# A change to a kernel

A Trainium2 kernel in Tile for eight cores. Each change is traced through the code before it is run; then its result is given, and at the end why.

## The inputs

From the reference program:

~~~python
kernel_name = 'mk_seq_preln_d1_jaxref_r8_60642f'
_drawn_inputs = setup_float32
def setup_float32(seed: int=0):
    np.random.seed(seed)
    _w = jnp.asarray
    def _L0_attn_setup():
        import jax, jax.numpy as jnp
        import numpy as np
        COSINE_SIM_SCALE = 8.0
        LN_EPS = 1e-05
        HEADS = 8
        def _l2norm(t, eps=1e-12):
            return t * jax.lax.rsqrt(jnp.sum(t * t, axis=-1, keepdims=True) + eps)
        key = jax.random.key(0)
        k1, k2, k3 = jax.random.split(key, 3)
        b, n, dim = (2, 256, 128)
        inner = 64
        return {'x': jax.random.normal(k1, (b, n, dim), dtype=jnp.float32), 'ln_w': jnp.ones((dim,), dtype=jnp.float32), 'ln_b': jnp.zeros((dim,), dtype=jnp.float32), 'w_qkv': jax.random.normal(k2, (dim, 3 * inner), dtype=jnp.float32) * 0.02, 'w_out': jax.random.normal(k3, (inner, dim), dtype=jnp.float32) * 0.02}
    _L0_attn_in = _L0_attn_setup()
    def _L0_ffn_setup():
        import jax, jax.numpy as jnp
        import numpy as np
        D, H, O, E, TOPK = (128, 512, 128, 8, 2)
        B, S = (4, 128)
        key = jax.random.key(0)
        ks = jax.random.split(key, 12)
        std = 0.02
        return {'hidden_states': jax.random.normal(ks[0], (B, S, D), dtype=jnp.float32), 'norm_weight': jnp.ones((D,), dtype=jnp.float32), 'router_w': jax.random.normal(ks[1], (E, D), dtype=jnp.float32) * std, 'sw1': jax.random.normal(ks[2], (D, H), dtype=jnp.float32) * (1.0 / np.sqrt(D)), 'sb1': jnp.zeros((H,), dtype=jnp.float32), 'sw2': jax.random.normal(ks[3], (H, O), dtype=jnp.float32) * (1.0 / np.sqrt(H)), 'sb2': jnp.zeros((O,), dtype=jnp.float32), 'ew1': jax.random.normal(ks[4], (E, D, H), dtype=jnp.float32) * (1.0 / np.sqrt(D)), 'eb1': jnp.zeros((E, H), dtype=jnp.float32), 'ew2': jax.random.normal(ks[5], (E, H, O), dtype=jnp.float32) * (1.0 / np.sqrt(H)), 'eb2': jnp.zeros((E, O), dtype=jnp.float32)}
    _L0_ffn_in = _L0_ffn_setup()
    _d = {'L0_attn_x': _L0_attn_in['x'], 'L0_attn_ln_w': _L0_attn_in['ln_w'], 'L0_attn_ln_b': _L0_attn_in['ln_b'], 'L0_attn_w_qkv': _L0_attn_in['w_qkv'], 'L0_attn_w_out': _L0_attn_in['w_out'], 'L0_ffn_norm_weight': _L0_ffn_in['norm_weight'], 'L0_ffn_router_w': _L0_ffn_in['router_w'], 'L0_ffn_sw1': _L0_ffn_in['sw1'], 'L0_ffn_sb1': _L0_ffn_in['sb1'], 'L0_ffn_sw2': _L0_ffn_in['sw2'], 'L0_ffn_sb2': _L0_ffn_in['sb2'], 'L0_ffn_ew1': _L0_ffn_in['ew1'], 'L0_ffn_eb1': _L0_ffn_in['eb1'], 'L0_ffn_ew2': _L0_ffn_in['ew2'], 'L0_ffn_eb2': _L0_ffn_in['eb2']}
    _x0 = _d['L0_attn_x']
    _d['L0_attn_x'] = jax.random.normal(jax.random.fold_in(jax.random.key(0), 1), (32, 256, 128), dtype=_x0.dtype)
    del _x0
    return _d
def setup_float32(seed=0):
    import zlib
    import numpy as np
    out = dict(_drawn_inputs(seed))
    spreads = {'L0_attn_ln_w': (1.0, 0.2),
     'L0_attn_ln_b': (0.0, 0.277),
     'L0_ffn_norm_weight': (1.0, 0.2),
     'L0_ffn_sb1': (0.0, 0.1),
     'L0_ffn_sb2': (0.0, 0.1),
     'L0_ffn_eb1': (0.0, 0.1),
     'L0_ffn_eb2': (0.0, 0.1)}
    factors = {}
    for name, (base, spread) in spreads.items():
        noise = np.random.default_rng([zlib.crc32(name.encode()), seed]).standard_normal(out[name].shape)
        drawn = base * np.exp(spread * noise) if base else spread * noise
        out[name] = jnp.asarray(drawn.astype(out[name].dtype))
    for name, factor in factors.items():
        out[name] = (out[name] * factor).astype(out[name].dtype)
    return out
def setup_inputs():
    return {k: jnp.asarray(v).astype(jnp.bfloat16) for k, v in setup_float32(0).items()}
~~~

## The kernel

This version passes the check below.

~~~python
from concourse import mybir
import concourse.bass as bass
from concourse.masks import make_identity
ACT = mybir.ActivationFunctionType
ALU = mybir.AluOpType
AX = mybir.AxisListType
F32 = mybir.dt.float32
BF = mybir.dt.bfloat16
LIMIT = 1.5
def input_shard_spec():
    return {"L0_attn_x": (("core_a", "core_b", "hbm"), None, None)}
class Buf:
    def __init__(self, make=None, ring=None):
        self.make, self.ring = make, ring
        self.writers, self.readers = [], []
        self.t = None
        self.before = None
class Op:
    __slots__ = ("ready", "opts", "deps", "bufs", "new", "prio", "lat", "start", "end", "eng", "fn", "order")
class Plan:
    def __init__(self):
        self.ops, self.free, self.ring_log, self.dma_free = [], {}, {}, 0.0
        self.slots = {}
    def op(self, opts, prio, r=(), w=(), after=(), lat=0.2, order=()):
        o = Op()
        o.opts, o.prio, o.lat, o.start, o.ready = opts, prio, lat, None, 0.0
        deps = set(after)
        o.new = []
        for b in r:
            deps.update(b.writers)
        for b in w:
            deps.update(b.readers)
            if not b.writers and b.make is not None:
                o.new.append(b)
        for b in r:
            b.readers.append(o)
        for b in w:
            b.writers.append(o)
        o.deps, o.bufs, o.order = deps, list(r) + list(w), list(order)
        self.ops.append(o)
        return o
    def run(self, t0, floor=None):
        todo, self.ops = self.ops, []
        for k in (floor or {}):
            self.free[k] = max(self.free.get(k, t0), floor[k])
        waiting = list(todo)
        order = []
        while waiting:
            cand = []
            for o in waiting:
                est = t0
                ok = all(d.start is not None for d in o.order)
                if not ok:
                    continue
                for d in o.deps:
                    if d.start is None:
                        ok = False
                        break
                    est = max(est, d.end + d.lat, d.ready)
                if not ok:
                    continue
                for b in o.new:
                    if b.ring is None:
                        continue
                    log = self.ring_log.setdefault(b.ring, [])
                    n = self.slots[b.ring]
                    if len(log) >= n:
                        for u in log[-n].writers + log[-n].readers:
                            if u.start is None:
                                ok = False
                                break
                            est = max(est, u.end + 0.2)
                    if not ok:
                        break
                if not ok:
                    continue
                best = None
                for eng, dur, fn in o.opts:
                    s = max([est] + [self.free.get(e, t0) for e in eng])
                    if best is None or s + dur < best[0] - 1e-9:
                        best = (s + dur, s, eng, dur, fn)
                cand.append((best, o))
            assert cand, "plan is stuck"
            first = min(cand, key=lambda c: (c[0][1], c[1].prio))
            (_, s0, e0, d0, _), _ = first
            pick = first
            for c in cand:
                if set(c[0][2]) & set(e0) and c[1].prio < pick[1].prio and c[0][1] <= s0 + 0.3 * d0:
                    pick = c
            (end, s, eng, dur, fn), o = pick
            o.start, o.end, o.eng, o.fn = s, end, eng, fn
            for e in eng:
                self.free[e] = end
            for b in o.new:
                if b.ring is not None:
                    self.ring_log[b.ring].append(b)
            waiting.remove(o)
            order.append(o)
            for b in o.new:
                b.t = b.make()
            fn()
        return max(o.end for o in order)
def kernel(tc, ins, outs):
    nc = tc.nc
    out = outs[0]
    x_d = ins["L0_attn_x"]
    P, D, H, E, NB = 128, 128, 512, 8, 4
    NE = E + 1
    EPS = 1e-5
    import contextlib
    with contextlib.ExitStack() as st:
        cp = st.enter_context(tc.sbuf_pool(name="const", bufs=1))
        hp = st.enter_context(tc.sbuf_pool(name="hid", bufs=5))
        fb = st.enter_context(tc.sbuf_pool(name="fall", bufs=2))
        dp = st.enter_context(tc.tile_pool(name="dram", bufs=NB, space=bass.MemoryType.DRAM))
        pools = {"s": (st.enter_context(tc.psum_pool(name="ps_s", bufs=2)), 2),
                 "a": (st.enter_context(tc.psum_pool(name="ps_a", bufs=2)), 2),
                 "h": (st.enter_context(tc.psum_pool(name="ps_h", bufs=3)), 3),
                 "y": (st.enter_context(tc.psum_pool(name="ps_y", bufs=1)), 1)}
        pl = Plan()
        for k, (_, n) in pools.items():
            pl.slots[k] = n
        pl.slots["hid"] = 5
        uid = [0]
        def sb(shape, dt, nm):
            uid[0] += 1
            nm = f"{nm}_{uid[0]}"
            return Buf(lambda: cp.tile(shape, dt, name=nm))
        def ps(shape, dt, nm, tag):
            pool = pools[tag][0]
            return Buf(lambda: pool.tile(shape, dt, name=nm, tag=tag), ring=tag)
        def mm(cols, n=1, ghz=1.95):
            return n * max(cols / ghz / 1e3, 0.03)
        x_sb = cp.tile([P, NB, 2, D], BF, name="x_sb")
        rowa = cp.tile([2, D], BF, name="rowa")
        rowb = cp.tile([1 + E, D], BF, name="rowb")
        wqkv = cp.tile([D, 192], BF, name="wqkv")
        w1r = cp.tile([D, NE, H], BF, name="w1r")
        w2 = cp.tile([P, NE, 4, D], BF, name="w2")
        wout = cp.tile([P, D], BF, name="wout")
        b2 = cp.tile([P, D], BF, name="b2")
        ident = cp.tile([P, P], BF, name="ident")
        X = [Buf() for _ in range(NB)]
        LNR, WQ, NWR, W1S, W2S, WO, B2, ID, KON, MASK, SEL = (Buf() for _ in range(11))
        W1R = [Buf() for _ in range(NE)]
        dma_t, hw_t = [0.0], [0.7]
        def load(eng, dst, src, us, w):
            hw_t[0] += 0.37
            start = max(dma_t[0], hw_t[0])
            dma_t[0] = start + us
            e = nc.sync if eng == "S" else nc.scalar
            def go():
                e.dma_start(out=dst, in_=src)
            o = pl.op([(eng, 0.37 if eng == "S" else 0.73, go)], 0, w=w)
            o.ready = start + us + 0.95
            return o
        load("S", x_sb[:, 0, :, :], x_d[0, :, :].rearrange("(t p) d -> p t d", p=P), 0.37, [X[0]])
        load("A", rowa[0:1, :], ins["L0_attn_ln_w"][:].unsqueeze(0), 0.0, [LNR])
        load("A", rowa[1:2, :], ins["L0_attn_ln_b"][:].unsqueeze(0), 0.0, [LNR])
        pl.op([("A", 1.3, lambda: nc.scalar.preload_act_table_set("natural_log_exp_and_others"))], 0)
        load("S", x_sb[:, 1, :, :], x_d[1, :, :].rearrange("(t p) d -> p t d", p=P), 0.37, [X[1]])
        load("S", wqkv[:], ins["L0_attn_w_qkv"][:, :], 0.27, [WQ])
        for b in range(2, NB):
            load("S", x_sb[:, b, :, :], x_d[b, :, :].rearrange("(t p) d -> p t d", p=P), 0.37, [X[b]])
        load("S", rowb[E:E + 1, :], ins["L0_ffn_norm_weight"][:].unsqueeze(0), 0.0, [NWR])
        load("S", w1r[:, 0, :], ins["L0_ffn_sw1"][:, :], 0.37, [W1R[0]])
        load("S", rowb[0:E, :], ins["L0_ffn_router_w"][:, :], 0.0, [NWR])
        for e in range(0, E, 2):
            load("S", w1r[:, 1 + e:3 + e, :], ins["L0_ffn_ew1"][e:e + 2, :, :].rearrange("e d h -> d e h"), 0.8, W1R[1 + e:3 + e])
        ZW = Buf()
        def zero_pads():
            nc.gpsimd.memset(wout[:], 0.0)
            nc.gpsimd.memset(b2[:], 0.0)
        pl.op([("G", 0.35, lambda: make_identity(nc, ident[:]))], 0, w=[ID])
        pl.op([("G", 0.3, zero_pads)], 0, w=[ZW])
        o = load("S", wout[0:64, :], ins["L0_attn_w_out"][:, :], 0.1, [WO])
        o.deps.update(ZW.writers)
        load("S", w2[:, 0, :, :], ins["L0_ffn_sw2"][:, :].rearrange("(c p) o -> p c o", c=4), 0.73, [W2S])
        for e in range(0, E, 4):
            load("S", w2[:, 1 + e:5 + e, :, :].rearrange("p e c o -> p (e c) o"), ins["L0_ffn_ew2"][e:e + 4, :, :].rearrange("e (c p) o -> p (e c) o", c=4), 2.9, [W2S])
        o = load("S", b2[0:E, :], ins["L0_ffn_eb2"][:, :], 0.0, [B2])
        o.deps.update(ZW.writers)
        o = load("S", b2[E:E + 1, :], ins["L0_ffn_sb2"][:].unsqueeze(0), 0.0, [B2])
        o.deps.update(ZW.writers)
        epsc = cp.tile([P, 3], F32, name="epsc")
        id0 = cp.tile([P, 1], F32, name="id0")
        onesf = cp.tile([P, 1], F32, name="onesf")
        maskf = cp.tile([P, P], F32, name="maskf")
        sel = cp.tile([E, E, P], BF, name="sel")
        def consts():
            nc.gpsimd.memset(epsc[:, 0:1], EPS * EPS)
            nc.gpsimd.memset(epsc[:, 1:2], 1e-12)
            nc.gpsimd.memset(epsc[:, 2:3], 1e-8 * EPS)
            nc.gpsimd.memset(onesf[:], 1.0)
            nc.gpsimd.tensor_copy(out=id0[:], in_=ident[:, 0:1])
        pl.op([("G", 0.3, consts)], 0, w=[KON], r=[ID])
        qkp, vaug, combp, onp, p16, m16, vh = [], [], [], [], [], [], []
        for i in range(NB):
            qkp.append(cp.tile([P, 2, 2, 8, 32], BF, name=f"qkp{i}"))
            vaug.append(cp.tile([P, 2, 8, 9], BF, name=f"vaug{i}"))
            combp.append(cp.tile([P, 2, P], BF, name=f"combp{i}"))
            onp.append(cp.tile([P, 2, P], BF, name=f"onp{i}"))
            p16.append(cp.tile([P, 2, 16], F32, name=f"p16{i}"))
            m16.append(cp.tile([P, 2, 8], F32, name=f"m16{i}"))
            vh.append(cp.tile([P, 2, D], BF, name=f"vh{i}"))
        ZQ = [Buf() for _ in range(NB)]
        ZO = [Buf() for _ in range(NB)]
        def zero_q(eng, i):
            eng.memset(qkp[i][:], 0.0)
            eng.memset(qkp[i][:, :, 0, :, 8:9], -1.0)
            eng.memset(qkp[i][:, :, 1, :, 8:9], 1.0)
            eng.memset(vaug[i][:, :, :, 8:9], 1.0)
        def zero_o(i):
            nc.gpsimd.memset(onp[i][:], 0.0)
            nc.gpsimd.memset(p16[i][:], 0.0)
            nc.gpsimd.memset(m16[i][:], 0.0)
            nc.gpsimd.memset(vh[i][:, :, 0:1], 1.0)
            nc.gpsimd.memset(combp[i][:], 0.0)
            nc.gpsimd.memset(combp[i][:, :, E:E + 1], 1.0)
        def mask():
            nc.gpsimd.memset(maskf[:], 0.0)
            nc.gpsimd.affine_select(out=maskf[:], in_=maskf[:], pattern=[[-1, P]], compare_op=ALU.is_ge, fill=-1e30, base=0,
                                    channel_multiplier=1)
        for i in range(NB):
            if i < 3:
                pl.op([("D", 0.65, lambda i=i: zero_q(nc.vector, i))], 1, w=[ZQ[i]])
            else:
                pl.op([("G", 1.1, lambda i=i: zero_q(nc.gpsimd, i))], 1, w=[ZQ[i]])
        for i in range(NB):
            pl.op([("G", 0.75, lambda i=i: zero_o(i))], 22 + 16 * i, w=[ZO[i]])
        pl.op([("G", 0.5, mask)], 3, w=[MASK])
        pl.op([("G", 1.0, lambda: nc.gpsimd.tensor_copy(out=sel[:], in_=ident[0:E, 0:E].unsqueeze(2).to_broadcast([E, E, P])))],
              23, w=[SEL], r=[ID])
        lncol = cp.tile([P, 2], F32, name="lncol")
        nrcol = cp.tile([P, 1 + E], F32, name="nrcol")
        cT = cp.tile([P, P], BF, name="cT")
        cTf = cp.tile([P, P], F32, name="cTf")
        rhl = cp.tile([P, 2, E], BF, name="rhl")
        wor = cp.tile([P, 2, E], BF, name="wor")
        woT = cp.tile([P, P], BF, name="woT")
        w1 = cp.tile([D, NE, 4, P], BF, name="w1")
        LN, NR, CT, CTF, RHL, WOR, WOT = (Buf() for _ in range(7))
        W1, W1Z = [Buf() for _ in range(NE)], [Buf() for _ in range(NE)]
        v = ps([P, 2], BF, "lnps", "a")
        pl.op([("T", 0.1, lambda v=v: nc.tensor.transpose(v.t[:], rowa[:], ident[0:2, 0:2]))], 5, r=[LNR, ID], w=[v])
        pl.op([("D", 0.08, lambda v=v: nc.vector.tensor_copy(out=lncol[:], in_=v.t[:]))], 5, r=[v], w=[LN])
        v = ps([P, 10], BF, "nrps", "h")
        pl.op([("T", 0.1, lambda v=v: nc.tensor.transpose(v.t[:, 0:1 + E], rowb[:], ident[0:1 + E, 0:1 + E]))], 39, r=[NWR, ID], w=[v])
        pl.op([("D", 0.08, lambda v=v: nc.vector.tensor_copy(out=nrcol[:], in_=v.t[:, 0:1 + E]))], 39, r=[v], w=[NR])
        nwc = nrcol[:, E:E + 1]
        pl.op([("D", 0.16, lambda: nc.vector.tensor_scalar(cT[:], ident[:], id0[:], nwc, ALU.subtract, ALU.mult))], 39, r=[NR, KON, ID], w=[CT])
        def split(src, dst):
            nc.vector.tensor_scalar(dst[:, 0, :], src[:], -1.0, None, ALU.mult)
            nc.vector.scalar_tensor_tensor(dst[:, 1, :], src[:], -1.0, dst[:, 0, :], ALU.mult, ALU.subtract)
        def split_pos(src, dst):
            nc.vector.tensor_copy(out=dst[:, 0, :], in_=src[:])
            nc.vector.tensor_tensor(dst[:, 1, :], src[:], dst[:, 0, :], ALU.subtract)
        def router():
            pl.op([("D", 0.2, lambda: nc.vector.tensor_scalar(cTf[:], ident[:], -1.0 / D, nwc, ALU.add, ALU.mult))], 36, r=[NR], w=[CTF])
            v = ps([P, E], F32, "rC_ps", "h")
            pl.op([("T", 0.3, lambda v=v: nc.tensor.matmul(v.t[:], cTf[:], nrcol[:, 0:E], start=True, stop=True))], 36, r=[CTF], w=[v])
            pl.op([("D", 0.4, lambda v=v: split(v.t, rhl))], 36, r=[v], w=[RHL])
            v = ps([P, P], BF, "woT_ps", "h")
            pl.op([("T", 0.1, lambda v=v: nc.tensor.transpose(v.t[:], wout[:], ident[:]))], 36, r=[WO, ID], w=[v])
            pl.op([("D", 0.15, lambda v=v: nc.vector.tensor_copy(out=woT[:], in_=v.t[:]))], 36, r=[v], w=[WOT])
            v = ps([P, E], F32, "wor_ps", "h")
            def wor_mm(v):
                nc.tensor.matmul(v.t[:], woT[:], rhl[:, 0, :], start=True, stop=False)
                nc.tensor.matmul(v.t[:], woT[:], rhl[:, 1, :], start=False, stop=True)
            pl.op([("T", 0.3, lambda v=v: wor_mm(v))], 36, r=[WOT, RHL], w=[v])
            pl.op([("D", 0.4, lambda v=v: split_pos(v.t, wor))], 36, r=[v], w=[WOR])
        def prep(e, prio):
            v = ps([P, H], F32, "w1ps", "h")
            def go():
                nc.tensor.matmul(v.t[:], cT[:], w1r[:, e, :], start=True, stop=True)
            pl.op([("T", 0.45, go)], prio, r=[CT, W1R[e]], w=[v])
            pl.op([("A", 0.48, lambda: nc.scalar.copy(w1[:, e, :, :], v.t[:].rearrange("d (c p) -> d c p", c=4)))],
                  prio, r=[v], w=[W1Z[e]])
        def biases():
            pl.op([("S", 0.37, lambda: nc.sync.dma_start(out=w1[0:1, 0, :, :].rearrange("o c p -> o (c p)"),
                                                        in_=ins["L0_ffn_sb1"][:].unsqueeze(0)))], 41, r=[W1Z[0]], w=[W1[0]], lat=2.1)
            pl.op([("S", 0.37, lambda: nc.sync.dma_start(out=w1[0:1, 1:NE, :, :].rearrange("o e c p -> o (e c p)"),
                                                        in_=ins["L0_ffn_eb1"][:, :].rearrange("e h -> (e h)").unsqueeze(0)))],
                  41, r=W1Z[1:], w=W1[1:], lat=2.1)
        ssa = cp.tile([P, NB, 32], F32, name="ssa")
        rka = cp.tile([P, NB, 32], F32, name="rka")
        every = cp.tile([P, NB + 1, 8, 2 * D], BF, name="every")
        QK = [Buf() for _ in range(NB)]
        VA = [Buf() for _ in range(NB)]
        RK = [Buf() for _ in range(NB)]
        XRT = [sb([P, 256], BF, "xrT") for _ in range(NB)]
        def attn1(b, pr):
            mv, rs1, xn, xT, sq = sb([P, 2, 2], F32, "mv"), sb([P, 2], F32, "rs1"), sb([P, 2, D], BF, "xn"), \
                sb([P, 2, P], BF, "xT"), sb([P, 2, P], F32, "sq")
            st6 = cp.tile([P, 2, 6], F32, name=f"st6_{b}")
            S6 = [Buf(), Buf()]
            for t in range(2):
                pl.op([("D", 0.2, lambda t=t: nc.vector.bn_stats(st6[:, t, :], x_sb[:, b, t, :]))], pr, r=[X[b]], w=[S6[t]], lat=0.13)
            for t in range(2):
                pl.op([("D", 0.08, lambda t=t: nc.vector.bn_aggr(mv.t[:, t, :], st6[:, t, :]))], pr, r=[S6[t]], w=[mv])
            LNV = sb([P, 2], F32, "lnv")
            pl.op([("A", 0.19, lambda: nc.scalar.activation(LNV.t[:], mv.t[:, :, 1], ACT.Ln, bias=epsc[:, 0:1], scale=1.0 + EPS))],
                  pr, r=[mv, KON], w=[LNV])
            pl.op([("A", 0.1, lambda: nc.scalar.activation(rs1.t[:], LNV.t[:], ACT.Exp, scale=-0.5))], pr, r=[LNV], w=[rs1])
            XN = [Buf(), Buf()]
            xn.writers = []
            for t in range(2):
                def go(eng, t=t):
                    eng.tensor_scalar(xn.t[:, t, :], x_sb[:, b, t, :], mv.t[:, t, 0:1], rs1.t[:, t:t + 1], ALU.subtract, ALU.mult)
                pl.op([("D", 0.22, lambda go=go: go(nc.vector)), ("G", 0.76, lambda go=go: go(nc.gpsimd))], pr, r=[rs1], w=[xn])
            tag = "a" if b < 2 else "h"
            xps = ps([P, 2, P], BF, "xT_ps", tag)
            def tr():
                for t in range(2):
                    nc.tensor.transpose(xps.t[:, t, :], xn.t[:, t, :], ident[:])
            pl.op([("T", 0.22, tr)], pr, r=[xn, ID], w=[xps])
            pl.op([("A", 0.45, lambda: nc.scalar.activation(xT.t[:], xps.t[:], ACT.Identity, bias=lncol[:, 1:2], scale=lncol[:, 0:1])),
                   ("D", 0.32, lambda: nc.vector.tensor_scalar(xT.t[:], xps.t[:], lncol[:, 0:1], lncol[:, 1:2], ALU.mult, ALU.add))],
                  pr, r=[xps, LN], w=[xT])
            qps = ps([P, 2, 192], F32, "qkv_ps", tag)
            def proj():
                for t in range(2):
                    nc.tensor.matmul(qps.t[:, t, :], xT.t[:, t, :], wqkv[:], start=True, stop=True)
            pl.op([("T", 0.32, proj)], pr, r=[xT, WQ], w=[qps])
            pl.op([("A", 0.26, lambda: nc.scalar.activation(sq.t[:], qps.t[:, :, 0:128], ACT.Square))], pr, r=[qps], w=[sq])
            pl.op([("D", 0.34, lambda: nc.vector.tensor_reduce(ssa[:, b, :], sq.t[:].rearrange("p t (g d) -> p (t g) d", d=8),
                                                              AX.X, ALU.add))], pr, r=[sq], w=[RK[b]])
            SS = Buf()
            SS.writers = list(RK[b].writers)
            LK = sb([P, 32], F32, "lk")
            pl.op([("A", 0.21, lambda: nc.scalar.activation(LK.t[:], ssa[:, b, :], ACT.Ln, bias=epsc[:, 1:2]))], pr, r=[SS, KON], w=[LK])
            pl.op([("A", 0.12, lambda: nc.scalar.activation(rka[:, b, :], LK.t[:], ACT.Exp, scale=-0.5))], pr, r=[LK], w=[RK[b]])
            pl.op([("A", 0.16, lambda: nc.scalar.copy(vaug[b][:, :, :, 0:8], qps.t[:, :, 128:192].rearrange("p t (h d) -> p t h d", d=8)))],
                  pr + 0.5, r=[qps, ZQ[b]], w=[VA[b]])
            for t in range(2):
                pl.op([("D", 0.2, lambda t=t: nc.vector.tensor_tensor(
                    qkp[b][:, t, :, :, 0:8].rearrange("p q h d -> p (q h) d"),
                    qps.t[:, t, 0:128].rearrange("p (g d) -> p g d", d=8),
                    rka[:, b, t * 16:(t + 1) * 16].unsqueeze(2).to_broadcast([P, 16, 8]), ALU.mult))], pr, r=[qps, RK[b], ZQ[b]], w=[QK[b]])
        def rawx(b, pr):
            v = ps([P, 2, P], BF, "xr_ps", "h")
            def tr():
                for t in range(2):
                    nc.tensor.transpose(v.t[:, t, :], x_sb[:, b, t, :], ident[:])
            pl.op([("T", 0.22, tr)], pr, r=[X[b], ID], w=[v], order=QK[max(b, 1)].writers)
            pl.op([("A", 0.27, lambda: nc.scalar.copy(XRT[b].t[:], v.t[:].rearrange("p t f -> p (t f)"))),
                   ("D", 0.2, lambda: nc.vector.tensor_copy(out=XRT[b].t[:], in_=v.t[:].rearrange("p t f -> p (t f)")))],
                  pr, r=[v], w=[XRT[b]])
        def qk_transposes(b, dst):
            for g in range(2):
                for q in range(2):
                    for t in range(2):
                        nc.tensor.transpose(dst[:, q, g, t * 128:(t + 1) * 128],
                                            qkp[b][:, t, q, g * 4:(g + 1) * 4, :].rearrange("p h d -> p (h d)"), ident[:])
        def row_max(batches):
            for b in batches:
                qT_ps = pools["y"][0].tile([P, 2, 2, 256], BF, name="qTm_ps", tag="y")
                qk_transposes(b, qT_ps)
                qT = fb.tile([P, 2, 2, 256], BF, name="qTm")
                nc.vector.tensor_copy(out=qT[:], in_=qT_ps[:])
                for t in range(2):
                    for r in range(4):
                        sm = pools["y"][0].tile([P, 2, 256], F32, name="sm", tag="y")
                        for g in range(2):
                            nc.tensor.matmul(sm[:, g, 0:128 * (t + 1)], qT[32 * r:32 * r + 32, 0, g, t * 128:(t + 1) * 128],
                                             qT[32 * r:32 * r + 32, 1, g, 0:128 * (t + 1)],
                                             start=True, stop=True, tile_position=(32 * r, 0))
                        sx = fb.tile([P, 2, 256], F32, name="sx")
                        if t:
                            nc.vector.tensor_copy(out=sx[:, :, 0:128], in_=sm[:, :, 0:128])
                        nc.vector.tensor_tensor(sx[:, :, t * 128:(t + 1) * 128], sm[:, :, t * 128:(t + 1) * 128],
                                                maskf[:].unsqueeze(1).to_broadcast([P, 2, 128]), ALU.add)
                        m = fb.tile([P, 2], F32, name="mx")
                        nc.vector.tensor_reduce(m[:], sx[:, :, 0:128 * (t + 1)], AX.X, ALU.max)
                        for g in range(2):
                            nc.vector.tensor_scalar(qkp[b][:, t, 0, 4 * g + r, 8:9], m[:, g:g + 1], -1.0, -1.0, ALU.mult, ALU.add)
        def check(batches, pr):
            n, b0 = len(batches), batches[0]
            okc, ok1 = cp.tile([P, n], F32, name=f"okc{b0}"), cp.tile([P, n], F32, name=f"ok1{b0}")
            flag = cp.tile([1, 1], mybir.dt.int32, name=f"flag{b0}")
            OK, OK1, FL = Buf(), Buf(), Buf()
            def either(dur, go):
                return [("D", dur, lambda: go(nc.vector)), ("G", dur + 0.11, lambda: go(nc.gpsimd))]
            for i, b in enumerate(batches):
                n2, n3 = sb([P, 32], F32, "n2"), sb([P, 32], F32, "n3")
                pl.op(either(0.1, lambda e, b=b, n2=n2: e.tensor_tensor(n2.t[:], ssa[:, b, :], rka[:, b, :], ALU.mult)), pr, r=[RK[b]], w=[n2])
                pl.op(either(0.1, lambda e, b=b, n2=n2, n3=n3: e.tensor_tensor(n3.t[:], n2.t[:], rka[:, b, :], ALU.mult)),
                      pr, r=[RK[b], n2], w=[n3])
                pl.op([("D", 0.1, lambda i=i, n3=n3: nc.vector.tensor_reduce(okc[:, i:i + 1], n3.t[:], AX.X, ALU.max))], pr, r=[n3], w=[OK], lat=0.13)
            pl.op([("D", 0.07, lambda: nc.vector.tensor_scalar(ok1[:], okc[:], LIMIT, None, ALU.is_le))], pr, r=[OK], w=[OK1])
            v = ps([1, 1], F32, "cnt_ps", "h")
            def count():
                for i in range(n):
                    nc.tensor.matmul(v.t[:], ok1[:, i:i + 1], onesf[:], start=(i == 0), stop=(i == n - 1))
            pl.op([("T", 0.06 * n, count)], pr, r=[OK1, KON], w=[v])
            pl.op([("D", 0.08, lambda: nc.vector.tensor_copy(out=flag[:], in_=v.t[:]))], pr, r=[v], w=[FL], lat=0.1)
            def branch():
                ok = nc.values_load(flag[0:1, 0:1], engines=[mybir.EngineType.PE, mybir.EngineType.DVE], min_val=0, max_val=n * P)
                with tc.If(ok < n * P):
                    row_max(batches)
            pl.op([("TD", 1.1, branch)], pr, r=[FL, MASK, ID] + [QK[b] for b in batches], w=[SAFE[b] for b in batches])
        SAFE = [Buf() for _ in range(NB)]
        S = [dict() for _ in range(NB)]
        def attn2(b, pr):
            s = S[b]
            qps = ps([P, 2, 2, 256], BF, "qT_ps", "a")
            qT = sb([P, 2, 2, 256], BF, "qT")
            pl.op([("T", 0.6, lambda: qk_transposes(b, qps.t))], pr, r=[QK[b], SAFE[b], ID], w=[qps])
            for q in range(2):
                pl.op([("D", 0.33, lambda q=q: nc.vector.tensor_copy(out=qT.t[:, q, :, :], in_=qps.t[:, q, :, :])),
                       ("A", 0.48, lambda q=q: nc.scalar.copy(qT.t[:, q, :, :], qps.t[:, q, :, :]))], pr, r=[qps], w=[qT])
            pT0 = cp.tile([P, 4, 2, 256], BF, name=f"pT0_{b}")
            pT1 = cp.tile([P, 4, 2, 128], BF, name=f"pT1_{b}")
            P0, P1 = [Buf(), Buf()], [Buf(), Buf()]
            M0, M1 = [Buf(), Buf()], [Buf(), Buf()]
            for r in range(4):
                v = ps([P, 2, 256], F32, "s0", "s")
                def sc(r=r, v=v):
                    for g in range(2):
                        nc.tensor.matmul(v.t[:, g, :], qT.t[32 * r:32 * r + 32, 1, g, 0:128], qT.t[32 * r:32 * r + 32, 0, g, :],
                                         start=True, stop=True, tile_position=(32 * r, 0))
                pl.op([("T", 0.35, sc)], pr, r=[qT], w=[v])
                pl.op([("A", 0.48, lambda r=r, v=v: nc.scalar.activation(pT0[:, r, :, :], v.t[:], ACT.Exp, scale=8.0))], pr, r=[v], w=[P0[r // 2]])
                if r % 2:
                    def am(r=r):
                        nc.gpsimd.affine_select(out=pT0[:, r - 1:r + 1, :, 0:128], in_=pT0[:, r - 1:r + 1, :, 0:128],
                                                pattern=[[0, 4], [1, 128]], compare_op=ALU.is_ge, fill=0.0, base=0, channel_multiplier=-1)
                    pl.op([("G", 0.58, am)], pr, r=[P0[r // 2]], w=[M0[r // 2]])
            for r in range(4):
                v = ps([P, 2, 128], F32, "s1", "s")
                def sc1(r=r, v=v):
                    for g in range(2):
                        nc.tensor.matmul(v.t[:, g, :], qT.t[32 * r:32 * r + 32, 1, g, 128:256], qT.t[32 * r:32 * r + 32, 0, g, 128:256],
                                         start=True, stop=True, tile_position=(32 * r, 0))
                pl.op([("T", 0.25, sc1)], pr, r=[qT], w=[v])
                pl.op([("A", 0.26, lambda r=r, v=v: nc.scalar.activation(pT1[:, r, :, :], v.t[:], ACT.Exp, scale=8.0))], pr, r=[v], w=[P1[r // 2]])
                if r % 2:
                    def am1(r=r):
                        nc.gpsimd.affine_select(out=pT1[:, r - 1:r + 1, :, :], in_=pT1[:, r - 1:r + 1, :, :], pattern=[[0, 4], [1, 128]],
                                                compare_op=ALU.is_ge, fill=0.0, base=0, channel_multiplier=-1)
                    pl.op([("G", 0.58, am1)], pr, r=[P1[r // 2]], w=[M1[r // 2]])
            ops_ = ps([P, 2, 8, 9], F32, "o_ps", "a")
            def av():
                for r in range(4):
                    for g in range(2):
                        h = g * 4 + r
                        nc.tensor.matmul(ops_.t[:, 0, h, :], pT0[:, r, g, 0:128], vaug[b][:, 0, h, :], start=True, stop=True)
                        nc.tensor.matmul(ops_.t[:, 1, h, :], pT0[:, r, g, 128:256], vaug[b][:, 0, h, :], start=True, stop=False)
                        nc.tensor.matmul(ops_.t[:, 1, h, :], pT1[:, r, g, :], vaug[b][:, 1, h, :], start=False, stop=True)
            pl.op([("T", 0.75, av)], pr, r=M0 + M1 + [VA[b]], w=[ops_])
            rec = sb([P, 2, 8], F32, "rec")
            ON, oT = Buf(), sb([P, 2, P], BF, "oT")
            pl.op([("D", 0.17, lambda: nc.vector.reciprocal(rec.t[:], ops_.t[:, :, :, 8]))], pr, r=[ops_], w=[rec])
            pl.op([("D", 0.2, lambda: nc.vector.tensor_tensor(
                onp[b][:, :, 0:64].rearrange("p t (h d) -> p t h d", d=8), ops_.t[:, :, :, 0:8],
                rec.t[:].unsqueeze(3).to_broadcast([P, 2, 8, 8]), ALU.mult))], pr, r=[ops_, rec, ZO[b]], w=[ON])
            tps = ps([P, 2, P], BF, "oT_ps", "a")
            def tr():
                for t in range(2):
                    nc.tensor.transpose(tps.t[:, t, :], onp[b][:, t, :], ident[:])
            pl.op([("T", 0.2, tr)], pr, r=[ON, ID], w=[tps])
            pl.op([("D", 0.2, lambda: nc.vector.tensor_copy(out=oT.t[:], in_=tps.t[:])),
                   ("A", 0.27, lambda: nc.scalar.copy(oT.t[:], tps.t[:]))], pr, r=[tps], w=[oT])
            prj = ps([P, 2, D], F32, "pr", "a")
            def proj():
                for t in range(2):
                    nc.tensor.matmul(prj.t[:, t, :], oT.t[:, t, :], wout[:], start=True, stop=True)
            pl.op([("T", 0.2, proj)], pr, r=[oT, WO], w=[prj])
            x1 = sb([P, 2, D], F32, "x1")
            s["x1"] = x1
            pl.op([("D", 0.34, lambda: nc.vector.tensor_tensor(x1.t[:], prj.t[:], x_sb[:, b, :, :], ALU.add))], pr, r=[prj, X[b]], w=[x1])
            lg = ps([P, 2, E], F32, "lg", "a")
            def logits():
                for t in range(2):
                    xr, ot = XRT[b].t[:, t * 128:(t + 1) * 128], oT.t[:, t, :]
                    nc.tensor.matmul(lg.t[:, t, :], xr, rhl[:, 0, :], start=True, stop=False)
                    nc.tensor.matmul(lg.t[:, t, :], xr, rhl[:, 1, :], start=False, stop=False)
                    nc.tensor.matmul(lg.t[:, t, :], ot, wor[:, 0, :], start=False, stop=False)
                    nc.tensor.matmul(lg.t[:, t, :], ot, wor[:, 1, :], start=False, stop=True)
            pl.op([("T", 0.3, logits)], pr + 0.5, r=[oT, XRT[b], RHL, WOR], w=[lg])
            st6, mv = cp.tile([P, 2, 6], F32, name=f"st6b_{b}"), sb([P, 2, 2], F32, "mvb")
            S6 = [Buf(), Buf()]
            for t in range(2):
                pl.op([("D", 0.2, lambda t=t: nc.vector.bn_stats(st6[:, t, :], x1.t[:, t, :]))], pr, r=[x1], w=[S6[t]], lat=0.13)
            for t in range(2):
                pl.op([("D", 0.08, lambda t=t: nc.vector.bn_aggr(mv.t[:, t, :], st6[:, t, :]))], pr, r=[S6[t]], w=[mv])
            ln2, rs2 = sb([P, 2], F32, "ln2"), sb([P, 2], F32, "rs2")
            pl.op([("A", 0.19, lambda: nc.scalar.activation(ln2.t[:], mv.t[:, :, 1], ACT.Ln, bias=epsc[:, 2:3], scale=1.0 + 1e-8))],
                  pr, r=[mv, KON], w=[ln2], lat=0.13)
            pl.op([("A", 0.1, lambda: nc.scalar.activation(rs2.t[:], ln2.t[:], ACT.Exp, scale=-0.5))], pr, r=[ln2], w=[rs2])
            VH = Buf()
            for t in range(2):
                pl.op([("D", 0.26, lambda t=t: nc.vector.tensor_scalar(vh[b][:, t, 1:D], x1.t[:, t, 1:D], mv.t[:, t, 0:1], rs2.t[:, t:t + 1],
                                                                      ALU.subtract, ALU.mult))], pr, r=[x1, mv, rs2, ZO[b]], w=[VH])
            vT = sb([P, 256], BF, "vT")
            s["vT"] = vT
            vps = ps([P, 2, P], BF, "vT_ps", "a")
            def trv():
                for t in range(2):
                    nc.tensor.transpose(vps.t[:, t, :], vh[b][:, t, :], ident[:])
            pl.op([("T", 0.2, trv)], pr, r=[VH, ID], w=[vps])
            pl.op([("D", 0.2, lambda: nc.vector.tensor_copy(out=vT.t[:], in_=vps.t[:].rearrange("p t f -> p (t f)"))),
                   ("A", 0.27, lambda: nc.scalar.copy(vT.t[:], vps.t[:].rearrange("p t f -> p (t f)")))], pr, r=[vps], w=[vT])
            ex, ex1, p = sb([P, 2, E], F32, "ex"), sb([P, 2, E], F32, "ex1"), p16[b]
            for t in range(2):
                pl.op([("A", 0.08, lambda t=t: nc.scalar.activation(ex.t[:, t, :], lg.t[:, t, :], ACT.Exp, scale=rs2.t[:, t:t + 1]))],
                      pr, r=[lg, rs2], w=[ex])
            PV, top, M2, rest, den, den1, se, CB = Buf(), sb([P, 2, 8], F32, "top"), Buf(), sb([P, 2, 16], F32, "rest"), \
                sb([P, 2], F32, "den"), sb([P, 2], F32, "den1"), sb([P, 2, E], F32, "se"), Buf()
            pl.op([("D", 0.08, lambda: nc.vector.tensor_scalar(ex1.t[:], ex.t[:], 1.0, None, ALU.add))], pr, r=[ex], w=[ex1], lat=0.13)
            pl.op([("D", 0.17, lambda: nc.vector.reciprocal(p[:, :, 0:E], ex1.t[:]))], pr, r=[ex1, ZO[b]], w=[PV], lat=0.13)
            for t in range(2):
                pl.op([("D", 0.08, lambda t=t: nc.vector.max(top.t[:, t, :], p[:, t, 0:E]))], pr, r=[PV], w=[top], lat=0.13)
            pl.op([("D", 0.07, lambda: nc.vector.tensor_copy(out=m16[b][:, :, 0:2], in_=top.t[:, :, 0:2]))], pr, r=[top], w=[M2], lat=0.13)
            pl.op([("D", 0.07, lambda: nc.vector.scalar_tensor_tensor(den.t[:], top.t[:, :, 0], 1e-6, top.t[:, :, 1], ALU.add, ALU.add))],
                  pr, r=[top], w=[den], lat=0.13)
            for t in range(2):
                pl.op([("D", 0.09, lambda t=t: nc.vector.match_replace(rest.t[:, t, :], m16[b][:, t, :], p[:, t, :], 0.0))],
                      pr, r=[M2, PV], w=[rest], lat=0.13)
            pl.op([("D", 0.08, lambda: nc.vector.reciprocal(den1.t[:], den.t[:]))], pr, r=[den], w=[den1], lat=0.13)
            pl.op([("D", 0.09, lambda: nc.vector.tensor_tensor(se.t[:], p[:, :, 0:E], rest.t[:, :, 0:E], ALU.subtract))],
                  pr, r=[rest, PV], w=[se], lat=0.13)
            pl.op([("D", 0.09, lambda: nc.vector.tensor_tensor(combp[b][:, :, 0:E], se.t[:], den1.t[:].unsqueeze(2).to_broadcast([P, 2, E]),
                                                              ALU.mult))], pr, r=[se, den1, ZO[b]], w=[CB])
            cps = ps([P, 2, P], BF, "cT_ps", "a")
            def trc():
                for t in range(2):
                    nc.tensor.transpose(cps.t[:, t, :], combp[b][:, t, :], ident[:])
            pl.op([("T", 0.2, trc)], pr, r=[CB, ID], w=[cps])
            combT = sb([P, 256], BF, "combT")
            s["combT"] = combT
            pl.op([("D", 0.2, lambda: nc.vector.tensor_copy(out=combT.t[:], in_=cps.t[:].rearrange("p t f -> p (t f)"))),
                   ("A", 0.27, lambda: nc.scalar.copy(combT.t[:], cps.t[:].rearrange("p t f -> p (t f)")))], pr, r=[cps], w=[combT])
            xe = cp.tile([P, E, 256], BF, name=f"xe_{b}")
            XE = [Buf() for _ in range(E // 2)]
            s["xe"], s["XE"] = xe, XE
            if b == 0:
                for i in range(E // 2):
                    v = ps([P, 2, 256], F32, "cb_ps", "h")
                    def bc(i=i, v=v):
                        for k in range(2):
                            nc.tensor.matmul(v.t[:, k, :], sel[:, 2 * i + k, :], combT.t[0:E, :], start=True, stop=True)
                    pl.op([("T", 0.3, bc)], pr, r=[combT, SEL], w=[v])
                    pl.op([("D", 0.6, lambda i=i, v=v: nc.vector.tensor_tensor(
                        xe[:, 2 * i:2 * i + 2, :], v.t[:], vT.t[:].unsqueeze(1).to_broadcast([P, 2, 256]), ALU.mult))], pr, r=[v, vT], w=[XE[i]])
                return
            CD, CBT = Buf(lambda: dp.tile([E, 256], BF, name="cd")), sb([P, E, 256], BF, "cB")
            pl.op([("S", 0.4, lambda: nc.sync.dma_start(out=CD.t[:, :], in_=combT.t[0:E, :]))], pr, r=[combT], w=[CD], lat=2.0)
            pl.op([("S", 0.4, lambda: nc.sync.dma_start(out=CBT.t[:].rearrange("p e f -> p (e f)"),
                                                        in_=CD.t[:, :].rearrange("e f -> (e f)").partition_broadcast(P)))],
                  pr, r=[CD], w=[CBT], lat=3.6)
            for i in range(E // 2):
                def mul(eng, i=i):
                    eng.tensor_tensor(xe[:, 2 * i:2 * i + 2, :], CBT.t[:, 2 * i:2 * i + 2, :],
                                      vT.t[:].unsqueeze(1).to_broadcast([P, 2, 256]), ALU.mult)
                pl.op([("D", 0.35, lambda mul=mul: mul(nc.vector)), ("G", 1.12, lambda mul=mul: mul(nc.gpsimd))], pr, r=[CBT, vT], w=[XE[i]])
        chain = []
        def ffn(b, t0, nt, slot, pr):
            s = S[b]
            ntok = nt * 128
            per = 512 // ntok
            lo = t0 * 128
            y = ps([P, nt, D], F32, "y", "y")
            steps = [(e, c) for e in range(NE) for c in range(0, 4, per)]
            pend = []
            firstop = []
            def layer2(n, h):
                e, c = steps[n]
                def go():
                    for k in range(per):
                        for t in range(nt):
                            nc.tensor.matmul(y.t[:, t, :], h.t[:, k, t * 128:(t + 1) * 128], w2[:, e, c + k, :],
                                             start=(n == 0 and k == 0 and t == 0), stop=False, skip_group_check=True)
                o = pl.op([("T", mm(128, 4), go)], pr + 0.1 + 0.01 * n, r=[h, W2S], w=[y], after=firstop)
                if not firstop:
                    firstop.append(o)
            for n, (e, c) in enumerate(steps):
                hps = ps([P, per, ntok], F32, "hps", "h")
                h = Buf(lambda: hp.tile([P, per, ntok], BF, name="h", tag="h"), ring="hid")
                def l1(e=e, c=c, hps=hps):
                    rhs = s["vT"].t[:, lo:lo + ntok] if e == 0 else s["xe"][:, e - 1, lo:lo + ntok]
                    for k in range(per):
                        nc.tensor.matmul(hps.t[:, k, :], w1[:, e, c + k, :], rhs, start=True, stop=True)
                src = s["vT"] if e == 0 else s["XE"][(e - 1) // 2]
                chain[:] = [pl.op([("T", mm(512), l1)], pr + 0.01 * n, r=[src, W1[e]], w=[hps], order=chain)]
                pl.op([("A", 0.48, lambda h=h, hps=hps: nc.scalar.activation(h.t[:], hps.t[:], ACT.Relu)),
                       ("D", 0.6, lambda h=h, hps=hps: nc.vector.tensor_scalar(h.t[:], hps.t[:], 0.0, None, ALU.max))],
                      pr + 0.01 * n, r=[hps], w=[h])
                pend.append((n, h))
                if len(pend) > 2:
                    layer2(*pend.pop(0))
            for q in pend:
                layer2(*q)
            def bias():
                for t in range(nt):
                    nc.tensor.matmul(y.t[:, t, :], s["combT"].t[:, lo + t * 128:lo + (t + 1) * 128], b2[:], start=False, stop=True,
                                     skip_group_check=True)
            pl.op([("T", mm(128, nt), bias)], pr + 0.3, r=[s["combT"], B2], w=[y], after=list(y.writers))
            mine = sb([P, nt, D], BF, "mine")
            pl.op([("D", 0.07 + 0.135 * nt, lambda: nc.vector.tensor_tensor(mine.t[:], y.t[:], s["x1"].t[:, t0:t0 + nt, :], ALU.add))],
                  pr - 50, r=[y, s["x1"]], w=[mine])
            GOT = Buf()
            dst = every[:, slot, :, 0:nt * D]
            pl.op([("G", 0.2, lambda: box["cc"].remote_dma_broadcast_einops(
                dst, mine.t[:].rearrange("p t d -> p (t d)"), remote_sem=box["cc"].sems[slot], repeat="R p f -> S p R f"))],
                pr - 50, r=[mine], w=[GOT], lat=4.0)
            pl.op([("G", 0.05, lambda: box["cc"].wait_inc(box["cc"].sems[slot], 16, acquire=[dst]))], 1000 + slot, r=[GOT], w=[GOT],
                  after=GOT.writers)
            for t in range(nt):
                def store(t=t):
                    nc.sync.dma_start(out=out[:, :, :].rearrange("(r b) (t p) d -> b t p r d", b=NB, p=P)[b, t0 + t, :, :, :],
                                      in_=every[:, slot, :, t * D:(t + 1) * D])
                pl.op([("S", 0.4, store)], 1000, r=[GOT])
        box = {}
        for b in range(NB):
            attn1(b, 10 if b == 0 else 30 + b)
        for b in range(NB):
            rawx(b, 37 + 0.1 * b)
        check([0], 12)
        check([1, 2, 3], 35)
        router()
        for e in range(NE):
            prep(e, 40 + 0.1 * e)
        biases()
        for b in range(NB):
            attn2(b, 20 if b == 0 else 100 + 10 * b)
        for b in range(NB - 1):
            ffn(b, 0, 2, b, 200 + 10 * b)
        ffn(NB - 1, 0, 1, NB - 1, 230)
        ffn(NB - 1, 1, 1, NB, 240)
        with tc.collective(replica_groups=[list(range(8))], shared_outs=[every[:]], sems=NB + 1) as cc:
            box["cc"] = cc
            with tc.manual_schedule():
                t = pl.run(0.0)
        print("plan", t)
~~~

## The check

Each version is built for the chip and then run in the instruction-level simulator with its race detector on. The run must end, and the outputs must be finite and agree with the reference within bounds. A version can fail by a data race, a semaphore race, a deadlock, NaN or inf, wrong values, a read of memory that it has not written, or a refusal by the build. The simulator fills memory that was never written with NaN and refuses most reads of bytes that still belong to an earlier tile. Tile gives a tile its slot at its first write; tiles of one tag take their slots in the order in which the code first writes them, while other ready work may be reordered; a deadlock over slots is found when the kernel is built.

## Change 1, to the kernel above

~~~diff
--- before.py
+++ after.py
@@ -7,6 +7,7 @@
 F32 = mybir.dt.float32
 BF = mybir.dt.bfloat16
 LIMIT = 1.5
+FILL = 0.85
 def input_shard_spec():
     return {"L0_attn_x": (("core_a", "core_b", "hbm"), None, None)}
 class Buf:
@@ -16,16 +17,16 @@
         self.t = None
         self.before = None
 class Op:
-    __slots__ = ("ready", "opts", "deps", "bufs", "new", "prio", "lat", "start", "end", "eng", "fn", "order")
+    __slots__ = ("ready", "opts", "deps", "bufs", "new", "prio", "lat", "start", "end", "eng", "fn", "order", "cold")
 class Plan:
     def __init__(self):
         self.ops, self.free, self.ring_log, self.dma_free = [], {}, {}, 0.0
-        self.slots = {}
+        self.slots, self.idle = {}, None
     def op(self, opts, prio, r=(), w=(), after=(), lat=0.2, order=()):
         o = Op()
         o.opts, o.prio, o.lat, o.start, o.ready = opts, prio, lat, None, 0.0
         deps = set(after)
-        o.new = []
+        o.new, o.cold = [], False
         for b in r:
             deps.update(b.writers)
         for b in w:
@@ -88,6 +89,15 @@
                 if set(c[0][2]) & set(e0) and c[1].prio < pick[1].prio and c[0][1] <= s0 + 0.3 * d0:
                     pick = c
             (end, s, eng, dur, fn), o = pick
+            if "T" in eng and self.idle is not None and not o.cold:
+                t, n = self.free.get("T", t0), 0
+                while t + self.idle[0] <= s - 0.1 and n < 12:
+                    t += self.idle[0]
+                    n += 1
+                for _ in range(int(n * FILL + 0.5)):
+                    self.idle[1]()
+            elif o.cold:
+                self.idle = None
             o.start, o.end, o.eng, o.fn = s, end, eng, fn
             for e in eng:
                 self.free[e] = end
@@ -396,6 +406,7 @@
             pl.op([("D", 0.08, lambda: nc.vector.tensor_copy(out=flag[:], in_=v.t[:]))], pr, r=[v], w=[FL], lat=0.1)
             def branch():
                 ok = nc.values_load(flag[0:1, 0:1], engines=[mybir.EngineType.PE, mybir.EngineType.DVE], min_val=0, max_val=n * P)
+                scratch.clear()
                 with tc.If(ok < n * P):
                     row_max(batches)
             pl.op([("TD", 1.1, branch)], pr, r=[FL, MASK, ID] + [QK[b] for b in batches], w=[SAFE[b] for b in batches])
@@ -572,6 +583,7 @@
                             nc.tensor.matmul(y.t[:, t, :], h.t[:, k, t * 128:(t + 1) * 128], w2[:, e, c + k, :],
                                              start=(n == 0 and k == 0 and t == 0), stop=False, skip_group_check=True)
                 o = pl.op([("T", mm(128, 4), go)], pr + 0.1 + 0.01 * n, r=[h, W2S], w=[y], after=firstop)
+                o.cold = True
                 if not firstop:
                     firstop.append(o)
             for n, (e, c) in enumerate(steps):
@@ -611,7 +623,7 @@
                     nc.sync.dma_start(out=out[:, :, :].rearrange("(r b) (t p) d -> b t p r d", b=NB, p=P)[b, t0 + t, :, :, :],
                                       in_=every[:, slot, :, t * D:(t + 1) * D])
                 pl.op([("S", 0.4, store)], 1000, r=[GOT])
-        box = {}
+        box, scratch = {}, []
         for b in range(NB):
             attn1(b, 10 if b == 0 else 30 + b)
         for b in range(NB):
@@ -628,6 +640,16 @@
             ffn(b, 0, 2, b, 200 + 10 * b)
         ffn(NB - 1, 0, 1, NB - 1, 230)
         ffn(NB - 1, 1, 1, NB, 240)
+        warm = cp.tile([P, H], BF, name="warm")
+        warmed = []
+        def keep_warm():
+            if not scratch:
+                if not warmed:
+                    nc.vector.memset(warm[:], 0.0)
+                    warmed.append(1)
+                scratch.append(pools["y"][0].tile([P, H], F32, name="scratch", tag="y"))
+            nc.tensor.matmul(scratch[0][:], warm[:, 0:P], warm[:], start=True, stop=True)
+        pl.idle = (0.27, keep_warm)
         with tc.collective(replica_groups=[list(range(8))], shared_outs=[every[:]], sems=NB + 1) as cc:
             box["cc"] = cc
             with tc.manual_schedule():
~~~

### Trace

1. The hunks, in order.
 - `FILL = 0.85` is added, a Python constant.
 - `Op` gains the slot `cold`, and `Plan` gains `self.idle = None`. `op()` sets `o.cold = False`.
 - In `run`, before the chosen op is emitted, an idle stretch on "T" calls `self.idle[1]()` up to ten times. A cold op sets `self.idle = None` instead.
 - `branch()` calls `scratch.clear()` after `values_load` and before `tc.If`.
 - `layer2` ops get `o.cold = True`.
 - `scratch = []` is created beside `box`.
 - `warm` ([128, 512] bf16, SBUF, 1 KiB per partition), `keep_warm` and `pl.idle = (0.27, keep_warm)` are added. `keep_warm` writes a [128, 512] fp32 PSUM tile of tag "y", pool `ps_y`, bufs=1.

2. Python names. Every op passes through `op()`, so `o.cold` exists before `run` reads it, and it is in `__slots__`. `branch` and `keep_warm` run only inside `pl.run(0.0)`, after `scratch`, `warm` and `warmed` are bound. In `run` the new local `n` overwrites the earlier slot count `n`, but that one is reassigned by `n = self.slots[b.ring]` before each use. `t` is not used elsewhere in `run`, and `s` still holds the chosen start, so these hold together.

3. Does the filler alter the plan? It advances a local `t`, never `self.free["T"]`, and appends nothing to `ring_log`. The chosen start, end and engine were fixed before it. The sequence of original ops is therefore exactly the old one, with matmuls and one memset inserted.

4. Loop counts. Suppose the first T op is planned at 2.5 with free T = 0. The test is `t + 0.27 <= 2.4`, so t steps through 0.27 to 2.16 and n = 8; `int(8*0.85+0.5)` = 7 calls. With a gap of 0.4, t + 0.27 <= s - 0.1 holds once: n = 1 and `int(1.35)` = 1 call. With a very long gap n stops at 12, giving `int(10.7)` = 10 calls. With no gap there are none. All counts are finite.

5. Who writes `warm`? The first call finds `scratch` empty and `warmed` empty, emits `nc.vector.memset(warm[:], 0.0)` over all 512 columns, and then the matmul. Both the stationary `warm[:, 0:P]` and the moving `warm[:]` lie inside the written range. Later calls skip the memset through `warmed`, and nobody writes `warm` again. The matmul reads a tracked tile, so Tile orders it after the memset; later matmuls follow on the same queue. Could the memset sit behind a Vector instruction that needs a later PE instruction? Vector work already emitted depends only on ops with a planned start, which were emitted earlier. There is no cycle.

6. Operand legality. Contraction is 128, M = 128 and N = 512 bf16, with output 512 × 4 = 2048 bytes, exactly one bank. The output is fp32 PSUM from TensorE. The Trainium skill's PSUM page limits a matmul output to one bank of 512 fp32, which this meets. PSUM pools total 2 + 2 + 3 + 1 = 8 banks, and the scratch tile adds no slot, since the old y tiles are [P, nt, D] F32 or 2 KiB `qTm_ps`/`sm` tiles of one bank.

7. The serious question: can the single "y" slot be held by `scratch` while another y tile is first written, and `scratch` be written again afterwards? That would be a slot cycle. The y users are `row_max` (`qT_ps`, `sm`) and `ffn` (`y`).

8. Case `row_max`, batch 0. Before the branch op, whose engines are "TD", filler may run; it precedes `fn()`. Then `branch` does `values_load` and `scratch.clear()`, and then `row_max` asks for `qTm_ps`. The old scratch object is unreachable and gets no further access, so its release depends only on matmuls already issued. `qTm_ps` can take the slot. After the If, the next filler finds the list empty and makes a fresh scratch tile, whose first write follows the last `sm` reads.

9. Case `row_max`, batches 1 to 3. The same clear comes first. Filler cannot fire inside the If body, because it is called only between planned ops. So every scratch tile lives entirely between two branches.

10. Case `ffn`. The first T instruction touching `y` of batch 0 is `layer2(0, h)`, since `firstop` goes as `after` to the others and bias comes `after=list(y.writers)`. It is cold, so `self.idle = None` runs before `b.t = b.make()`. No scratch write follows for the rest of the run, so `y` takes the slot after finished scratch users. Batches 1 to 3 and the two halves of the last batch meet `idle is None` too. If the second branch were planned after that point, its clear would only empty a list that never refills.

11. Does the filler damage an open accumulation? The skill's PSUM page says `start` clears written bits over a whole bank and quadrant. Scratch lives only in the y bank, and no filler runs once `layer2` begins. Other groups, such as `wor_ps`, `lg`, `cnt_ps` and `o_ps`, sit in banks of "h" and "a", which two live tiles never share. Their groups are also complete within one `fn()`, between fillers. For `y` itself, the first matmul has `start=True` with n == 0, k == 0, t == 0, so it clears bits the scratch set across all 512 columns; t = 1 then overwrites on clear bits. Stale scratch bits do no harm.

12. Bank collision or row-tile overlap. Scratch has no reader. Its PE writes are followed by PE writes of `qTm_ps` or `y`, in program order on TensorE, full-array rather than row-tiled. After `sm`, whose last access is a Vector read, a new scratch write comes from PE; the Tile slot release makes it wait. Where the If is not taken, the fresh scratch relates to the If exactly as the first `y` write after a branch does: a PE write into a slot whose users are inside the block. The old scratch to `qTm_ps` handover has both sides on PE.

13. NaN: `warm` is all zeros, the products are zeros and nobody reads them. A tile written and never read is not a read of unwritten memory. `warm` adds 1 KiB of SBUF; the large tiles (`every` 20 KiB, `xe` 16, `pT0` 16, `cB` 12, three weight arrays of 9 each) leave wide room below the limit.

14. Weighing. The riskiest new access is the scratch matmul in the one-slot tag "y". It is closed by `scratch.clear()` ahead of `row_max` and by `self.idle = None` ahead of the first `y` write. A small remainder lies in how the builder treats a never-read tile released inside a conditional. The forecast is a pass with unchanged outputs.

Verdict before the run: it passes the check (chance of passing: 88 in 100).

### Result

The version passed the check.

## Why change 1 passed

A near version deadlocked:

~~~text
concourse.bass_interp.DeadlockException: Deadlock detected!
Tile qTm_ps_424 (needed by I-423, BassTileConditionalBlock from kernel.py::409) is waiting for a slot of tag 'y' of pool 'ps_y' (bufs=1); all of that tag's slots are held by scratch_253.
If the tiles on a line above must be live at the same time, raise bufs= for their tag or give some of them another tag.
Core 0, ins I-514, InstTensorReduce from kernel.py::336 deadlocked waiting for instruction I-423, BassTileConditionalBlock from kernel.py::409 to start in instruction I-514
[cut]
~~~

From that version to this one:

~~~diff
--- before.py
+++ after.py
@@ -407,4 +407,5 @@
             def branch():
                 ok = nc.values_load(flag[0:1, 0:1], engines=[mybir.EngineType.PE, mybir.EngineType.DVE], min_val=0, max_val=n * P)
+                scratch.clear()
                 with tc.If(ok < n * P):
                     row_max(batches)
@@ -623,5 +624,5 @@
                                       in_=every[:, slot, :, t * D:(t + 1) * D])
                 pl.op([("S", 0.4, store)], 1000, r=[GOT])
-        box = {}
+        box, scratch = {}, []
         for b in range(NB):
             attn1(b, 10 if b == 0 else 30 + b)
@@ -641,8 +642,10 @@
         ffn(NB - 1, 1, 1, NB, 240)
         warm = cp.tile([P, H], BF, name="warm")
-        scratch = []
+        warmed = []
         def keep_warm():
             if not scratch:
-                nc.vector.memset(warm[:], 0.0)
+                if not warmed:
+                    nc.vector.memset(warm[:], 0.0)
+                    warmed.append(1)
                 scratch.append(pools["y"][0].tile([P, H], F32, name="scratch", tag="y"))
             nc.tensor.matmul(scratch[0][:], warm[:, 0:P], warm[:], start=True, stop=True)
~~~

The weakest place is tag "y". Pool `ps_y` has `bufs=1`, and the filler's `scratch` tile shares that slot with `qTm_ps` and `sm` in `row_max` and with `y` in `ffn`. A slot passes on only after every access of its holder, including accesses emitted later in the code.

In the near version `scratch` was made once and kept in the list. Filler emitted after a `branch()` wrote the same tile that filler before it had written. The tile's release then waited for matmuls behind the conditional block, while the block needed the slot for `qTm_ps`. The message names this holding: `qTm_ps_424`, needed by the conditional block I-423, waits for a slot held by `scratch_253`. That later filler kept the tile live is read from the code.

`scratch.clear()` ahead of `with tc.If(ok < n * P):` drops the handle, so the old tile's last access precedes the block, and the next filler makes a fresh tile after it. The first `y` is protected separately: its first write is in `layer2`, whose op has `o.cold = True`, so `self.idle = None` ends the filler before that write. `if not warmed:` only keeps `warm` from being zeroed again for each fresh tile. The deciding slot rule comes from the message and the stated tile rules.

On a chip. No chip run of this version is shown, and a pass in the simulator leaves that open.

The trace in hindsight. The forecast was right. Steps 7 to 10 decided it, above all step 8: clearing the list leaves the old tile with no access after the block.

Step 9 is false in "every scratch tile lives entirely between two branches": with two `check` calls, filler before the first branch uses a tile made before both, and any made after the second lives until the first `layer2`. The needed fact, that no scratch tile is written on both sides of a branch, still holds.

The counts in steps 4, 6 and 13 recompute correctly. Step 14 kept a doubt about a never-read tile released around a conditional, resting on unseen builder behaviour; the pass settles it for this build.

To carry over. When filler work borrows a single-slot tag that a conditional block also allocates from, check that no borrowed tile is accessed on both sides of the block, and that the borrowing ends before the tag's next long-lived tile is first written.
